# A change to a kernel

A Trainium2 kernel in raw Bass. Each change is traced through the code before it is run; then its result is given, and at the end why.

## The inputs

From the reference program:

~~~python
kernel_name = 'mk_adaln_d1_jaxref_r4_66eb12'
_drawn_inputs = setup_inputs
def setup_inputs(seed: int=0):
    np.random.seed(seed)
    _w = jnp.asarray
    def _L0_attn_setup():
        import jax, jax.numpy as jnp
        import numpy as np
        D_MODEL = 256
        N_HEADS = 16
        TOP_FACTOR = 5
        key = jax.random.key(seed)
        ks = jax.random.split(key, 9)
        B, L, D = (2, 1024, D_MODEL)
        s = 0.02
        return {'x': jax.random.normal(ks[0], (B, L, D), dtype=jnp.float32), 'Wq': jax.random.normal(ks[1], (D, D), dtype=jnp.float32) * s, 'bq': jnp.zeros((D,), dtype=jnp.float32), 'Wk': jax.random.normal(ks[2], (D, D), dtype=jnp.float32) * s, 'bk': jnp.zeros((D,), dtype=jnp.float32), 'Wv': jax.random.normal(ks[3], (D, D), dtype=jnp.float32) * s, 'bv': jnp.zeros((D,), dtype=jnp.float32), 'Wo': jax.random.normal(ks[4], (D, D), dtype=jnp.float32) * s, 'bo': jnp.zeros((D,), dtype=jnp.float32)}
    _L0_attn_in = _L0_attn_setup()
    def _L0_ffn_setup():
        import jax, jax.numpy as jnp
        import numpy as np
        H, F, E, TOPK = (256, 1024, 8, 2)
        B, S = (4, 256)
        key = jax.random.key(seed)
        ks = jax.random.split(key, 7)
        s_h = 1.0 / np.sqrt(H)
        s_f = 1.0 / np.sqrt(F)
        return {'x': jax.random.normal(ks[0], (B, S, H), dtype=jnp.float32), 'router_w': jax.random.uniform(ks[1], (H, E), jnp.float32, -s_h, s_h), 'router_b': jax.random.uniform(ks[2], (E,), jnp.float32, -s_h, s_h), 'w1': jax.random.uniform(ks[3], (E, H, F), jnp.float32, -s_h, s_h), 'b1': jax.random.uniform(ks[4], (E, F), jnp.float32, -s_h, s_h), 'w2': jax.random.uniform(ks[5], (E, F, H), jnp.float32, -s_f, s_f), 'b2': jax.random.uniform(ks[6], (E, H), jnp.float32, -s_f, s_f)}
    _L0_ffn_in = _L0_ffn_setup()
    _L0_c = _w((lambda *s: np.random.randn(*s).astype(np.float32) * 0.05)(2, 256))
    _L0_wmod = _w((lambda *s: np.random.randn(*s).astype(np.float32) * 0.05)(256, 6 * 256) * 256 ** (-0.5))
    _d = {'L0_attn_x': _L0_attn_in['x'], 'L0_attn_Wq': _L0_attn_in['Wq'], 'L0_attn_bq': _L0_attn_in['bq'], 'L0_attn_Wk': _L0_attn_in['Wk'], 'L0_attn_bk': _L0_attn_in['bk'], 'L0_attn_Wv': _L0_attn_in['Wv'], 'L0_attn_bv': _L0_attn_in['bv'], 'L0_attn_Wo': _L0_attn_in['Wo'], 'L0_attn_bo': _L0_attn_in['bo'], 'L0_ffn_router_w': _L0_ffn_in['router_w'], 'L0_ffn_router_b': _L0_ffn_in['router_b'], 'L0_ffn_w1': _L0_ffn_in['w1'], 'L0_ffn_b1': _L0_ffn_in['b1'], 'L0_ffn_w2': _L0_ffn_in['w2'], 'L0_ffn_b2': _L0_ffn_in['b2'], 'L0_c': _L0_c, 'L0_wmod': _L0_wmod}
    _x0 = _d['L0_attn_x']
    _d['L0_attn_x'] = jax.random.normal(jax.random.fold_in(jax.random.key(seed), 1), (2, 2048, 256), dtype=_x0.dtype)
    del _x0
    return _d
def setup_inputs(seed=0):
    import zlib
    import numpy as np
    out = dict(_drawn_inputs(seed))
    spreads = {'L0_attn_bq': (0.0, 0.8),
     'L0_attn_bk': (0.0, 2.0),
     'L0_attn_bv': (0.0, 0.8),
     'L0_attn_bo': (0.0, 0.321)}
    factors = {'L0_attn_Wq': 8.0,
     'L0_attn_Wk': 8.0,
     'L0_attn_Wv': 8.0,
     'L0_attn_Wo': 8.0,
     'L0_ffn_router_b': 6.604,
     'L0_ffn_b1': 26.458,
     'L0_ffn_b2': 8.0}
    for name, (base, spread) in spreads.items():
        noise = np.random.default_rng([zlib.crc32(name.encode()), seed]).standard_normal(out[name].shape)
        drawn = base * np.exp(spread * noise) if base else spread * noise
        out[name] = jnp.asarray(drawn.astype(out[name].dtype))
    for name, factor in factors.items():
        out[name] = (out[name] * factor).astype(out[name].dtype)
    return out
~~~

## The kernel

This version passes the check below. Parts that the changes do not touch are left out, as marked.

~~~python
from contextlib import ExitStack
import concourse.bass as bass
from concourse import mybir
F32 = mybir.dt.float32
BF16 = mybir.dt.bfloat16
F16 = mybir.dt.float16
I32 = mybir.dt.int32
U32 = mybir.dt.uint32
ALU = mybir.AluOpType
ACT = mybir.ActivationFunctionType
AX = mybir.AxisListType.X
P = 128
B, L, D = 2, 2048, 256
H = 16
HD = D // H
N = B * H
TPB = L // P
NT = B * TPB
# ... lines 19 to 21 left out
QT = -(-TOP // P)
# ... lines 23 to 25 left out
SEG = 4
# ... lines 27 to 30 left out
KR = TERMS * HD
E, F, TOPK = 8, 1024, 2
FB = F // P
# ... lines 34 to 40 stand in the diff
        return
    eng.wait_ge(sem, value)
def places(nc, own, block):
    sems = []
    def clear():
        nc.clear_and_free_semaphores(sems)
        nc.all_engine_barrier()
    def sem(name):
        sems.append(nc.alloc_semaphore(f"{block}_{name}"))
        return sems[-1]
# ... lines 51 to 54 left out
def pipeline(eng, stages, trips=NT):
    lag = len(stages) - 1
    def step(q, c):
        for s, stage in enumerate(stages):
            t = 4 * q + c - s
            if stage is None or isinstance(t, int) and not 0 <= t < trips:
                continue
            stage(t, (c - s) % 4)
# ... lines 63 to 73 left out
class Chain:
    def __init__(self, eng, sem, base=0):
        self.eng, self.sem, self.base, self.n = eng, sem, base, 0
    def __call__(self, ins):
        ins.then_inc(self.sem, 1)
        self.n += 1
        self.eng.wait_ge(self.sem, self.base + self.n)
def setup_block(nc, ctx, io, cst):
    with ExitStack() as own:
        sb, ps, sem = places(nc, own, "setup")
# ... lines 84 to 96 left out
        c_here, w_here, wq_here, x_here = sem("c_here"), sem("w_here"), sem("wq_here"), [sem(f"x_here{i}") for i in range(8)]
# ... lines 98 to 103 left out
        with nc.Block() as block:
            @block.sync
            def _(sp):
                with nc.allow_non_contiguous_dma(reason="512 elements of the conditioning vector"):
                    for k in range(KD):
                        sp.dma_start(c_in[:, k * B:(k + 1) * B], io["c"][:, k * P:(k + 1) * P].rearrange("b p -> p b")).then_inc(c_here, 16)
                for i in range(8):
                    sp.dma_start(x[:, 4 * i:4 * i + 4, :], xv[:, 4 * i:4 * i + 4, :]).then_inc(x_here[i], 16)
                sp.wait_ge(mod_done, 12)
                sp.dma_start(io["mod_d"], mod[:, :, :]).then_inc(mod_saved, 16)
                sp.wait_ge(mod_saved, 16)
            @block.scalar
            def _(act):
# ... lines 117 to 131 left out
            def _(pool):
                pool.memset(cst["zero"][:, :], 0.0)
                step = Chain(pool, g_step)
                pool.memset(cst["eps"][:, :], EPS).then_inc(const_done, 1)
                step(pool.memset(cst["ident"][:, :], 0.0))
                pool.affine_select(out=cst["ident"][:, :], in_=cst["ident"][:, :], compare_op=ALU.not_equal, fill=1.0,
                                   base=0, pattern=[[-1, P]], channel_multiplier=1).then_inc(const_done, 1)
                step(pool.memset(cst["identb"][:, :], 0.0))
                pool.affine_select(out=cst["identb"][:, :], in_=cst["identb"][:, :], compare_op=ALU.not_equal, fill=1.0,
                                   base=0, pattern=[[-1, P]], channel_multiplier=1).then_inc(const_done, 1)
            @block.tensor
            def _(pe):
# ... lines 144 to 160 left out
            def _(dve):
# ... lines 162 to 192 left out
def project_block(nc, ctx, io, cst):
    with ExitStack() as own:
        sb, ps, sem = places(nc, own, "project")
        R = 4
# ... lines 197 to 205 left out
        x_here = [sem(f"x_here{i}") for i in range(R)]
        v_step, xh_done, h_done, h_ps, ht_done = sem("v_step"), sem("xh_done"), sem("h_done"), sem("h_ps"), sem("ht_done")
        qkv_ps, y_done, v_done, part0_done, sq_done = sem("qkv_ps"), sem("y_done"), sem("v_done"), sem("part0_done"), sem("sq_done")
        rest_done, part1_done, part2_done, norm_done, cleared = sem("rest_done"), sem("part1_done"), sem("part2_done"), sem("norm_done"), sem("cleared")
# ... lines 210 to 218 left out
        with nc.Block() as block:
            @block.sync
            def _(sp):
                def load(t, c):
                    wait(sp, h_done, t - R + 1)
                    sp.dma_start(x[c][:, :], row_of(xv[bass.ds(t, 1)].rearrange("a p d -> p a d"), D)).then_inc(x_here[c], 16)
                def clear(t, c):
                    sp.dma_start(row_of(attn[bass.ds(t, 1)].rearrange("a p d -> p a d"), W), cst["zero"][:, 0:W]).then_inc(cleared, 16)
                pipeline(sp, [load, None, None, clear])
                sp.wait_ge(cleared, 16 * NT)
# ... lines 229 to 279 left out
            def _(pe):
# ... lines 281 to 295 left out
def select_block(nc, ctx, io, cst):
    with ExitStack() as own:
        sb, ps, sem = places(nc, own, "select")
# ... lines 299 to 312 left out
        same = sb("same", [P, P], F16)
        before = sb("before", [P, P], F16)
        p_n = ps("p_n", [P, SEGL], F32)
        p_c = ps("p_c", [P, 512], F32)
        p_t = [ps(f"p_t{i}", [P, P], F32) for i in range(SEG)]
# ... lines 318 to 322 left out
        with nc.Block() as block:
            @block.gpsimd
            def _(pool):
                step = Chain(pool, g_step)
                step(pool.memset(same[:, :], 0.0))
                for s in range(-SEG + 1, SEG):
                    step(pool.affine_select(out=same[:, :], in_=same[:, :], compare_op=ALU.not_equal, fill=1.0,
                                            base=s * N, pattern=[[-1, P]], channel_multiplier=1))
                step(pool.memset(before[:, :], 0.0))
                for s in range(1, SEG):
                    step(pool.affine_select(out=before[:, :], in_=before[:, :], compare_op=ALU.not_equal, fill=1.0,
                                            base=s * N, pattern=[[-1, P]], channel_multiplier=1))
                pool.iota(cst["slots"][:, :], [[1, TOPE]], base=0, channel_multiplier=0, allow_small_or_imprecise_dtypes=True).then_inc(const_done, 1)
            @block.tensor
            def _(pe):
# ... lines 338 to 356 left out
            def _(dve):
# ... lines 358 to 367 left out
                base = step.n
# ... lines 369 to 387 left out
                dve.scalar_tensor_tensor(out=gt[:, :], in0=nv[:, :], scalar=0.0, in1=gt[:, :], op0=ALU.add, op1=ALU.add, accum_out=cnt[:, 0:1]).then_inc(cnt_done, 1)
# ... lines 389 to 392 left out
                dve.tensor_scalar(hit[:, :], nv[:, :], -1.0, None, ALU.add).then_inc(pos_done, 1)
                dve.wait_ge(pos_ps, 1)
                pos = cst["pos"].rearrange("p (s j) n -> p s j n", s=SEG)
                for j in range(per_seg):
                    dve.tensor_copy(pos[:, :, j, :], p_t[j][:, :].rearrange("p (s n) -> p s n", s=SEG)).then_inc(v_step, 1)
                    step.n += 1
                dve.wait_ge(v_step, step.n)
def attend_block(nc, ctx, io, cst):
    with ExitStack() as own:
        sb, ps, sem = places(nc, own, "attend")
# ... lines 403 to 428 left out
        idx = [sb(f"idx{i}", [P, QT], U32) for i in range(2)]
# ... lines 430 to 438 left out
        vh_done, hot_done = sem("vh_done"), sem("hot_done")
        k_here, q_here = [sem(f"k_here{i}") for i in range(U)], [sem(f"q_here{i}") for i in range(U)]
        k_ps, k_done, gather_ps, q_done, ids_done = sem("k_ps"), sem("k_done"), sem("gather_ps"), sem("q_done"), sem("ids_done")
        a_ps, a_done, mpart_done, mrow_ps, mrow_done = sem("a_ps"), sem("a_done"), sem("mpart_done"), sem("mrow_ps"), sem("mrow_done")
# ... lines 443 to 450 stand in the diff
        def parts(n, i, s):
            return qk[:, i, bass.ds(n, 1), s, :, :].rearrange("p a r d -> p (a r d)")
        def qspan(c):
            return c * P, QTAIL if c == QT - 1 else P
        def steps(eng, run):
            for c in range(U):
                run(c, c)
            with eng.Fori(1, N // U - 1) as i:
                for c in range(U):
                    run(U * i + c, c)
            for c in range(U):
                run(N - U + c, c)
        def has(n):
            return not isinstance(n, int) or 0 <= n < N
        with nc.Block() as block:
            @block.sync
            def _(sp):
                def stack(n, u):
                    sp.wait_ge(k_done, KQ * (n + 1))
                    for at, r in STACK_K:
                        sp.dma_start(kt[u][at * HD:(at + 1) * HD, :], kt[u][r * HD:(r + 1) * HD, :]).then_inc(k_here[u], 16)
                    sp.wait_ge(q_done, n + 1)
                    for at, r, count in STACK_Q:
                        sp.dma_start(qt[u][at * HD:(at + count) * HD, :], qg[u][r * HD:(r + count) * HD, :]).then_inc(q_here[u], 16)
                steps(sp, stack)
            @block.gpsimd
            def _(pool):
# ... lines 478 to 487 left out
                for g in range(GRP):
                    step(pool.affine_select(out=fold[:, :], in_=fold[:, :], compare_op=ALU.not_equal, fill=1.0,
                                            base=-32 * g, pattern=[[-1, HD + 1]], channel_multiplier=1))
                step(pool.memset(idw[:, :], float(H)))
                pool.affine_select(out=idw[:, :], in_=idw[:, :], compare_op=ALU.not_equal, fill=float(P * H),
                                   base=-(KR + 1), pattern=[[0, 1]], channel_multiplier=1).then_inc(const_done, 1)
                def spread_v(n, u):
# ... lines 495 to 503 stand in the diff
                    for c in range(QT):
                        q0, q = qspan(c)
                        pool.indirect_dma_start(out=io["attn_d"], out_offset=bass.IndirectOffsetOnAxis(ap=idx[u % 2][0:q, c:c + 1], axis=0),
                                                in_=outs[u % 2][0:q, c, :], in_offset=None).then_inc(scattered[u % 2], 16)
# ... lines 508 to 510 left out
                def run(n, u):
                    if has(n + 3):
# ... lines 513 to 522 stand in the diff
            def _(dve):
                def one_hot(n, i0, i1):
                    if i0 == 0:
                        wait(dve, gather_ps, n)
                    for i in range(i0, i1):
                        dve.tensor_scalar(hot[:, i, :], cst["slots"][:, :], cst["pos"][:, i, bass.ds(n, 1)], None, ALU.is_equal).then_inc(hot_done, 1)
                def maximum(n, u, j):
                    c, k = divmod(j, L // CH)
                    dve.wait_ge(a_ps, NCH * n + j + 1)
                    if c < QT - 1:
                        dve.tensor_reduce(mxh[:, c, k:k + 1], p_a[(u + j) % 2][:, :], AX, ALU.max).then_inc(a_done, 1)
                    else:
                        dve.tensor_reduce(mxh[:, c, 0:1], p_a[(u + j) % 2][:, 0:KPIECE], AX, ALU.max).then_inc(a_done, 1)
                def minus_maximum(n):
                    dve.wait_ge(a_done, NCH * (n + 1))
# ... lines 538 to 549 left out
                def finish(n, u):
                    dve.wait_ge(out_ps, n + 1)
                    wait(dve, scattered[u % 2], 16 * QT * (n // 2))
# ... lines 553 to 559 left out
                    last.then_inc(out_done, 1)
# ... lines 561 to 586 left out
            def _(act):
# ... lines 588 to 590 left out
                def gathered(n, u):
# ... lines 592 to 624 left out
            def _(pe):
# ... lines 626 to 631 left out
                def gather(n, i0, i1):
                    if i0 == 0:
                        pe.wait_ge(k_done, KQ * (n + 1))
                    for i in range(i0, i1):
                        pe.wait_ge(hot_done, TPB * n + i + 1)
                        pe.matmul(p_m[0:3 * HD, 0:TOPE], parts(n, i, 0), hot[:, i, :], start=(i == 0), stop=(i == TPB - 1))
                        last = pe.matmul(p_m[KR:KR + 2, 0:TOPE], number[:, i, :], hot[:, i, :],
                                         start=(i == 0), stop=(i == TPB - 1), tile_position=(0, KR))
                    if i1 == TPB:
                        last.then_inc(gather_ps, 1)
# ... lines 642 to 727 left out
def route_block(nc, ctx, io, cst):
    with ExitStack() as own:
        sb, ps, sem = places(nc, own, "route")
# ... lines 731 to 742 left out
        at = [sb(f"at{i}", [P, D], F32) for i in range(2)]
        x2 = [sb(f"x2{i}", [P, D], F32) for i in range(4)]
# ... lines 745 to 751 left out
        p_t = [ps(f"p_t{i}", [P, 512], F32) for i in range(2)]
# ... lines 753 to 768 left out
        x2v = io["x2_d"].rearrange("(t p) d -> t p d", p=P)
        h2v = io["h2_d"].rearrange("(t p) d -> t p d", p=P)
# ... lines 771 to 779 left out
        with nc.Block() as block:
            @block.sync
            def _(sp):
# ... lines 783 to 790 left out
                def load(t, c):
# ... lines 792 to 804 left out
                def save(t, c):
                    sp.wait_ge(x2_done, t + 1)
                    sp.dma_start(x2v[bass.ds(t, 1)].rearrange("a p d -> (a p) d"), x2[c][:, :]).then_inc(x2_saved[c], 16)
# ... lines 808 to 815 left out
            def _(pe):
# ... lines 817 to 822 left out
                def turn(t, c):
# ... lines 824 to 848 left out
            def _(act):
# ... lines 850 to 863 left out
                def copy_h(t, c):
                    act.wait_ge(h2_ps, t + 1)
                    wait(act, l_ps, t - 1)
                    act.activation(h2t[c % 2][:, :], p_h[c % 2][:, 0:D], ACT.Copy).then_inc(h2t_done, 1)
                pipeline(act, [copy_at, None, deviation, None, copy_h])
            @block.gpsimd
            def _(pool):
# ... lines 871 to 874 left out
                def bias(t, c):
                    pool.wait_ge(xin_here[c], 16 * (t // 4 + 1))
                    pool.tensor_tensor(xin[c][:, :], xin[c][:, :], boga[:, bass.ds(t // TPB, 1), :].rearrange("p a d -> p (a d)"), ALU.add).then_inc(xb_done, 1)
                def modulate(t, c):
# ... lines 879 to 883 left out
                    pool.tensor_tensor(h2[c][:, :], xn[c % 2][:, :], row(t // TPB, 1), ALU.add).then_inc(h2_done, 1)
                pipeline(pool, [bias, None, None, modulate])
            @block.vector
            def _(dve):
                dve.wait_ge(const_here, 16 * (6 + E))
                def residual(t, c):
# ... lines 890 to 895 left out
                    dve.tensor_tensor(x2[c][:, :], x2[c][:, :], xin[c][:, :], ALU.add).then_inc(x2_done, 1)
                    dve.wait_ge(x2_done, t + 1)
                    one(dve.bn_stats(st[:, :], x2[c][:, :]))
                    dve.sem_inc(stats_turn, 1)
                    dve.bn_aggr(mv[c][:, :], st[:, :]).then_inc(mv_done, 1)
                def cut(t, c):
                    dve.wait_ge(whi_done, t + 1)
                    dve.scalar_tensor_tensor(out=wpart(t // 4, c, 1), in0=piece(c), scalar=WSCALE, in1=wpart(t // 4, c, 0),
                                             op0=ALU.mult, op1=ALU.subtract).then_inc(wlo_done, 1)
                def normal(t, c):
# ... lines 906 to 909 left out
                    dve.tensor_scalar(xn[c % 2][:, :], x2[c][:, :], mv[c][:, 0:1], rstd[c % 2][:, 0:1], ALU.subtract, ALU.mult).then_inc(xn_done, 1)
                def add_rb(t, c):
                    dve.wait_ge(l_ps, t + 1)
                    dve.tensor_tensor(logit[:, bass.ds(t, 1), :].rearrange("p a e -> p (a e)"), p_l[c % 2][:, 0:E], rb[:, :], ALU.add).then_inc(l_done, 1)
                pipeline(dve, [cut, residual, None, normal, None, add_rb])
        with ExitStack() as mine:
            sb, ps, sem = places(nc, mine, "slots")
# ... lines 917 to 923 left out
            keep, te, incl, excl = (sb(x_, [P, E, NT], F32) for x_ in ("keepf", "te", "incl", "excl"))
            ci = sb("ci", [P, E], I32)
            tl, ends, start, onesE = (sb(x_, [P, E], F32) for x_ in ("tl", "ends", "start", "onesE"))
            jt = sb("jt", [P, TILES, E], F32)
            et = sb("et", [P, TILES], F32)
# ... lines 929 to 953 stand in the diff
                    step(pool.memset(keep[:, :, 0], 0.0))
# ... lines 955 to 976 stand in the diff
                    act.activation(ex[:, :], dl[:, :], ACT.Exp).then_inc(ex_done, 1)
                @block.tensor
                def _(pe):
                    pe.wait_ge(const_done, 1)
                    pe.wait_ge(both_done, 1)
# ... lines 982 to 987 stand in the diff
                    wide = lambda a: a.unsqueeze(2).broadcast_to(SH)
                    dve.wait_ge(const_done, 1)
                    src = logit
                    for k in range(TOPK):
# ... lines 992 to 999 left out
                    dve.tensor_tensor(both[:, :, :], oh[0][:, :, :], oh[1][:, :, :], ALU.add).then_inc(both_done, 1)
# ... lines 1001 to 1010 left out
                    step(dve.tensor_tensor_scan(ends[:, :], onesE[:, :], tl[:, :], 0.0, ALU.mult, ALU.add))
                    step(dve.tensor_tensor(start[:, :], ends[:, :], tl[:, :], ALU.subtract))
                    step(dve.tensor_scalar(start[:, :], start[:, :], float(MT), None, ALU.mult))
                    step(dve.tensor_tensor(posn[:, :, :], pm[:, 0:NT * E].rearrange("p (t e) -> p t e", e=E), excl[:, :, :].rearrange("p e t -> p t e"), ALU.add))
                    step(dve.tensor_tensor(posn[:, :, :], posn[:, :, :], start[:, :].unsqueeze(1).broadcast_to(SH), ALU.add))
# ... lines 1016 to 1026 stand in the diff
                    step(dve.tensor_scalar(cst["expert"][:, :], et[:, :], float(E - 1), None, ALU.min))
                    dve.wait_ge(ex_done, 1)
                    g = cst["gate"]
                    step(dve.tensor_scalar(slot[:, :], ex[:, :], 1.0, None, ALU.add))
                    step(dve.reciprocal(g[:, :, 0], slot[:, :]))
                    step(dve.tensor_tensor(g[:, :, 1], ex[:, :], g[:, :, 0], ALU.mult))
def expert_block(nc, ctx, io, cst):
    with ExitStack() as own:
        sb, ps, sem = places(nc, own, "expert")
        XB = 2
        xs = [sb(f"xs{i}", [P, SUB, D], F32) for i in range(XB)]
# ... lines 1038 to 1042 left out
        ys = [sb(f"ys{i}", [P, SUB, D], F32) for i in range(2)]
        p_x = ps("p_x", [P, KD, MT], F32)
        p_1 = [ps(f"p_1{i}", [P, 2, MT], F32) for i in range(4)]
        p_2 = [ps(f"p_2{i}", [P, 512], F32) for i in range(2)]
        x_here, y_saved = [sem(f"x_here{i}") for i in range(XB)], [sem(f"y_saved{i}") for i in range(2)]
# ... lines 1048 to 1055 stand in the diff
            for j in range(3):
                body(j, j % 2)
            with eng.Fori(1, TILES // 2 - 1) as i:
                body(2 * i + 1, 1)
                body(2 * i + 2, 0)
            for j in (TILES - 2, TILES - 1):
                body(j, j % 2)
        def has(j):
# ... lines 1064 to 1087 stand in the diff
                        for k in range(KD):
                            last = pe.transpose(p_x[:, k, s * P:(s + 1) * P], xs[u][:, s, k * P:(k + 1) * P], cst["ident"][:, :])
                    last.then_inc(x_ps, 1)
# ... lines 1091 to 1103 left out
                def output(j, u, g, e):
                    s, half = divmod(g, 2)
                    if half == 0:
                        wait(pe, y_done, SUB * j + s - SUB + 1)
# ... lines 1108 to 1116 left out
                def body(j, u):
                    e = expert_of(pe, j)
                    before = expert_of(pe, j - 1) if has(j - 1) else None
                    for g in range(G):
                        hidden(j, u, g, e)
                        if has(j - 1):
                            output(j - 1, 1 - u, g, before)
                        if g == 1 and has(j + 1):
                            turn(j + 1, 1 - u)
# ... lines 1126 to 1130 left out
            def _(act):
                def high(j, u):
                    act.wait_ge(x_ps, j + 1)
                    wait(act, h_ps, G * (j - 1))
                    act.activation(xhi[u][:, :, :], p_x[:, :, :], ACT.Copy).then_inc(xhi_done, 1)
                def body(j, u):
                    e = expert_of(act, j)
                    for g in range(G):
                        act.wait_ge(h_ps, G * j + g + 1)
                        wait(act, hlo_done, G * j + g - 1)
                        for f in range(2):
                            act.activation(hr[g % 2][:, f, :], p_1[g][:, f, :], ACT.Relu, bias=cst["b1t"][:, bass.ds(e * FB + 2 * g + f, 1)],
                                           scale=1.0 / WSCALE).then_inc(relu_done, 1)
                        if g == 1 and has(j + 1):
                            high(j + 1, 1 - u)
# ... lines 1146 to 1148 left out
            def _(dve):
                def finish(j, u):
                    e = expert_of(dve, j)
# ... lines 1152 to 1164 stand in the diff
                        dve.tensor_copy(hhi[u][:, 2 * g:2 * g + 2, :], hr[g % 2][:, :, :]).then_inc(hhi_done, 1)
                        dve.wait_ge(hhi_done, G * j + g + 1)
                        dve.tensor_tensor(hlo[u][:, 2 * g:2 * g + 2, :], hr[g % 2][:, :, :], hhi[u][:, 2 * g:2 * g + 2, :], ALU.subtract).then_inc(hlo_done, 1)
                        if g == 1 and has(j + 1):
# ... lines 1169 to 1268 stand in the diff
        cst = dict(ident=sb("ident", [P, P], F32), identb=sb("identb", [P, P], BF16), eps=sb("eps", [P, 1], F32))
        with ExitStack() as att:
            sb = lambda name, shape, dt: att.enter_context(nc.sbuf_tensor(name, shape, dt))[:]
            cst.update(slots=sb("slots", [P, TOPE], F16), pos=sb("pos", [P, TPB, N], F32), zero=sb("zero", [P, B * L * D // (P * NT)], F32))
            with ExitStack() as pre:
# ... lines 1274 to 1278 left out
                cst.update(v=att.enter_context(nc.sbuf_tensor("v", [P, TPB, B, D], F32, side="right"))[:],
                           qk3=att.enter_context(nc.sbuf_tensor("qk3", [P, TPB * N * 6 * HD], BF16, side="right"))[:])
                project_block(nc, ctx, io, cst)
                select_block(nc, ctx, io, cst)
# ... lines 1283 to 1289 stand in the diff
        combine_block(nc, ctx, io, cst)
_INS = {"x": "L0_attn_x", "Wq": "L0_attn_Wq", "bq": "L0_attn_bq", "Wk": "L0_attn_Wk", "bk": "L0_attn_bk",
# ... lines 1292 to 1294 left out
def kernel(**inputs):
# ... lines 1296 to 1299 left out
    arrays, io = {}, {}
    for short, name in _INS.items():
        a = np.ascontiguousarray(inputs[name])
        arrays[f"in_{name}"] = a
        io[short] = nc.dram_tensor(f"in_{name}", a.shape, mybir.dt.from_np(a.dtype), kind="ExternalInput").ap()
    io["out"] = nc.dram_tensor("out_x", (B, L, D), F32, kind="ExternalOutput").ap()
# ... lines 1306 to 1308 left out
~~~

## The check

Each version is built for the chip and then run in the instruction-level simulator with its race detector on. The run must end, and the outputs must be finite and agree with the reference within bounds. A version can fail by a data race, a semaphore race, a deadlock, NaN or inf, wrong values, a read of memory that it has not written, or a refusal by the build. The simulator fills memory that was never written with NaN and refuses most reads of bytes that still belong to an earlier tile. The race detector takes semaphore waits and drains, with what follows from them, as order. Queue order serves between TensorE's matmuls and transposes, except in the row-tile case below; on another engine it does not order a compute instruction's write after an earlier compute instruction's read, whatever the distance. It also counts as data races, when nothing orders them, two engines on one PSUM bank and 32-partition quadrant, reads included; two matmuls from different row tiles of one tiling mode into one bank and quadrant; and two Pool instructions in which different Q7 cores both read or both write the same 16 partitions, the cores being counted from each operand's start partition. A wait on an engine's compute instruction covers its earlier compute instructions. Most reads of SBUF or PSUM bytes last written under another tensor's name are refused, padding included.

## Change 1, to the kernel above

~~~diff
--- before.py
+++ after.py
@@ -34,7 +34,8 @@
 MT = 256
 SUB = MT // P
 TILES = NT * P * TOPK // MT + E - 1
-ZW = TILES * MT * D // (N * P)
+COLS = TILES * SUB
+IDLE = TOPK * NT * P
 WSCALE = 256.0
 def wait(eng, sem, value):
     if isinstance(value, int) and value <= 0:
@@ -443,8 +444,6 @@
         b_ps, prob_done, pv_ps, pvs_done, out_ps, out_done = sem("b_ps"), sem("prob_done"), sem("pv_ps"), sem("pvs_done"), sem("out_ps"), sem("out_done")
         scattered, const_done, g_step, v_step, read_done = [sem("scattered0"), sem("scattered1")], sem("const_done"), sem("g_step"), sem("v_step"), sem("read_done")
         turn, ones_done = sem("turn"), sem("ones_done")
-        cleared = sem("cleared")
-        rows = io["xs_d"].rearrange("r d -> (r d)").rearrange("(n p c w) -> n p c w", p=P, c=3, w=ZW // 3)
         VSTEP = 7
         qk = cst["qk3"].rearrange("p (i n s r d) -> p i n s r d", n=N, s=2, r=3, d=HD)
         vn = cst["v"].rearrange("p i b (h d) -> p i (b h) d", h=H)
@@ -495,9 +494,6 @@
                     wait(pool, pv_ps, GRP * (n - U + 1))
                     pool.sem_inc(turn, 1)
                     pool.tensor_copy(vh[u][:, :, 0:HD], vn[:, :, bass.ds(n, 1), :].rearrange("p i a d -> p i (a d)")).then_inc(vh_done, 1)
-                def clear(n):
-                    pool.dma_start(rows[bass.ds(n, 1)].rearrange("a p c w -> (a p) c w"),
-                                   cst["zero"][:, 0:ZW // 3].unsqueeze(1).broadcast_to([P, 3, ZW // 3])).then_inc(cleared, 16)
                 def scatter(n, u):
                     pool.wait_ge(out_done, n + 1)
                     pool.sem_inc(turn, 1)
@@ -513,10 +509,8 @@
                         spread_v(n + 3, (u + 3) % U)
                     if has(n - 1):
                         scatter(n - 1, (u - 1) % U)
-                    clear(n)
                 steps(pool, run)
                 scatter(N - 1, U - 1)
-                pool.wait_ge(cleared, 16 * N)
                 for u in range(2):
                     pool.wait_ge(scattered[u], 16 * QT * N // 2)
             @block.vector
@@ -929,25 +923,38 @@
             slot = sb("slot", [P, NT], F32)
             ex = sb("ex", [P, NT], F32)
             dl = sb("dl", [P, NT], F32)
-            hrow = [sb(f"hrow{i}", [P, D], F32) for i in range(4)]
-            idc = [sb(f"idc{i}", [P, TOPK], U32) for i in range(4)]
+            wide2 = [P, NT, TOPK]
+            slots, lanef, colf, tilef, tokenf = (sb(x_, wide2, F32) for x_ in ("slots", "lanef", "colf", "tilef", "tokenf"))
+            coli = sb("coli", wide2, I32)
+            ramp = sb("ramp", [P, P], F32)
+            idle = sb("idle", [P, COLS], F32)
+            lane1 = [sb(f"lane1{i}", [P, TOPK, P], BF16) for i in range(4)]
+            col1 = [sb(f"col1{i}", [P, TOPK, 2 * COLS], BF16) for i in range(4)]
+            idf, gef = sb("idf", [P, COLS], F32), sb("gef", [P, COLS], F32)
+            p_id = p_t[1]
+            hot_done, id_ps = sem("hot_done"), sem("id_ps")
             pm = p_t[0]
             const_done, g_step, v_step, both_done, rank_ps, dl_done, ex_done, slots_done = (
                 sem("c_done"), sem("g_step2"), sem("v_step2"), sem("both_done"), sem("rank_ps"), sem("dl_done"), sem("ex_done"), sem("slots_done"))
-            hrow_here, scattered, turn_sem, idc_done = [sem(f"hrow_here{i}") for i in range(4)], [sem(f"scat{i}") for i in range(4)], sem("turn2"), sem("idc_done")
             SHIFT = MT.bit_length() - 1
             def quads(eng, stage):
                 for c in range(4):
                     stage(c, c)
-                with eng.Fori(1, NT // 4) as q:
+                with eng.Fori(1, NT // 4 - 1) as q:
                     for c in range(4):
                         stage(4 * q + c, c)
+                for c in range(4):
+                    stage(NT - 4 + c, c)
             with nc.Block() as block:
                 @block.gpsimd
                 def _(pool):
                     step = Chain(pool, g_step)
                     pool.iota(rev[:, :, :], [[0, NT], [-1, E]], base=E, channel_multiplier=0, allow_small_or_imprecise_dtypes=True)
                     pool.iota(jt[:, :, :], [[1, TILES], [0, E]], base=0, channel_multiplier=0, allow_small_or_imprecise_dtypes=True)
+                    pool.iota(ramp[:, :], [[1, P]], base=0, channel_multiplier=0, allow_small_or_imprecise_dtypes=True)
+                    pool.iota(idle[:, :], [[P, COLS]], base=IDLE + P, channel_multiplier=1, allow_small_or_imprecise_dtypes=True)
+                    pool.iota(tilef[:, :, :], [[1, NT], [NT, TOPK]], base=1, channel_multiplier=0, allow_small_or_imprecise_dtypes=True)
+                    pool.iota(tokenf[:, :, :], [[0, NT], [0, TOPK]], base=0, channel_multiplier=1, allow_small_or_imprecise_dtypes=True)
                     pool.memset(full[:, :], 1.0)
                     pool.memset(onesE[:, :], 1.0)
                     step(pool.memset(keep[:, :, :], 1.0))
@@ -955,22 +962,6 @@
                     step(pool.memset(upper[:, :], 0.0))
                     pool.affine_select(out=upper[:, :], in_=upper[:, :], compare_op=ALU.is_ge, fill=1.0, base=0,
                                        pattern=[[-1, P]], channel_multiplier=1).then_inc(const_done, 1)
-                    def scatter(t, c):
-                        pool.wait_ge(hrow_here[c], 16 * (t // 4 + 1))
-                        pool.wait_ge(idc_done, t + 1)
-                        pool.sem_inc(turn_sem, 1)
-                        for k in range(TOPK):
-                            pool.indirect_dma_start(out=io["xs_d"], out_offset=bass.IndirectOffsetOnAxis(ap=idc[c][:, k:k + 1], axis=0),
-                                                    in_=hrow[c][:, :], in_offset=None).then_inc(scattered[c], 16)
-                    quads(pool, scatter)
-                    for c in range(4):
-                        pool.wait_ge(scattered[c], 16 * TOPK * NT // 4)
-                @block.sync
-                def _(sp):
-                    def load(t, c):
-                        wait(sp, scattered[c], 16 * TOPK * (t // 4))
-                        sp.dma_start(hrow[c][:, :], h2v[bass.ds(t, 1)].rearrange("a p d -> (a p) d")).then_inc(hrow_here[c], 16)
-                    quads(sp, load)
                 @block.scalar
                 def _(act):
                     act.wait_ge(dl_done, 1)
@@ -982,6 +973,14 @@
                     flat = both[:, :, :].rearrange("p t e -> p (t e)")
                     pe.matmul(pm[:, 0:NT * E], upper[:, :], flat, start=True, stop=True)
                     pe.matmul(pm[:, NT * E:2 * NT * E], full[:, :], flat, start=True, stop=True).then_inc(rank_ps, 1)
+                    def place(t, c):
+                        pe.wait_ge(hot_done, t + 1)
+                        first, final = isinstance(t, int) and t == 0, isinstance(t, int) and t == NT - 1
+                        for k in range(TOPK):
+                            last = pe.matmul(p_id[:, 0:2 * COLS], lane1[c][:, k, :], col1[c][:, k, :],
+                                             start=(first and k == 0), stop=(final and k == TOPK - 1))
+                        last.then_inc(id_ps, 1)
+                    quads(pe, place)
                 @block.vector
                 def _(dve):
                     step = Chain(dve, v_step)
@@ -1016,11 +1015,31 @@
                     for k in range(TOPK):
                         step(dve.tensor_tensor(w[:, :, :], posn[:, :, :], oh[k][:, :, :], ALU.mult))
                         step(dve.tensor_reduce(slot[:, :], w[:, :, :], AX, ALU.add))
-                        step(dve.tensor_copy(cst["slot"][:, :, k], slot[:, :]))
-                    def copy_idx(t, c):
-                        wait(dve, scattered[c], 16 * TOPK * (t // 4))
-                        dve.tensor_copy(idc[c][:, :], cst["slot"][:, bass.ds(t, 1), :].rearrange("p a k -> p (a k)")).then_inc(idc_done, 1)
-                    quads(dve, copy_idx)
+                        step(dve.tensor_copy(slots[:, :, k], slot[:, :]))
+                    step(dve.tensor_copy(coli[:, :, :], slots[:, :, :]))
+                    step(dve.tensor_scalar(coli[:, :, :], coli[:, :, :], P.bit_length() - 1, None, ALU.arith_shift_right))
+                    step(dve.tensor_copy(colf[:, :, :], coli[:, :, :]))
+                    step(dve.scalar_tensor_tensor(out=lanef[:, :, :], in0=colf[:, :, :], scalar=-float(P), in1=slots[:, :, :], op0=ALU.mult, op1=ALU.add))
+                    def one_hots(t, c):
+                        wait(dve, id_ps, t - 3)
+                        at = lambda a, k: a[:, bass.ds(t, 1), k]
+                        for k in range(TOPK):
+                            dve.tensor_scalar(lane1[c][:, k, :], ramp[:, :], at(lanef, k), None, ALU.is_equal)
+                            dve.tensor_scalar(col1[c][:, k, 0:COLS], ramp[:, 0:COLS], at(colf, k), at(tokenf, k), ALU.is_equal, ALU.mult)
+                            last = dve.tensor_scalar(col1[c][:, k, COLS:2 * COLS], ramp[:, 0:COLS], at(colf, k), at(tilef, k), ALU.is_equal, ALU.mult)
+                        last.then_inc(hot_done, 1)
+                    quads(dve, one_hots)
+                    dve.wait_ge(id_ps, NT)
+                    code = p_id[:, COLS:2 * COLS]
+                    step(dve.tensor_scalar(idf[:, :], code, float(P), -float(P), ALU.mult, ALU.add))
+                    step(dve.tensor_tensor(idf[:, :], idf[:, :], p_id[:, 0:COLS], ALU.add))
+                    step(dve.scalar_tensor_tensor(out=gef[:, :], in0=code, scalar=0.0, in1=idle[:, :], op0=ALU.is_equal, op1=ALU.mult))
+                    step(dve.tensor_tensor(gef[:, :], gef[:, :], idf[:, :], ALU.add))
+                    step(dve.tensor_copy(cst["drop"][:, :], gef[:, :]))
+                    step(dve.tensor_scalar(gef[:, :], idf[:, :], float(NT * P), -float(NT * P), ALU.is_ge, ALU.mult))
+                    step(dve.tensor_tensor(gef[:, :], gef[:, :], idf[:, :], ALU.add))
+                    step(dve.tensor_scalar(gef[:, :], gef[:, :], 0.0, None, ALU.max))
+                    step(dve.tensor_copy(cst["take"][:, :], gef[:, :]))
                     tall = [P, TILES, E]
                     step(dve.tensor_tensor(jt[:, :, :], jt[:, :, :], ends[:, :].unsqueeze(1).broadcast_to(tall), ALU.is_ge))
                     step(dve.tensor_reduce(et[:, :], jt[:, :, :], AX, ALU.add))
@@ -1048,8 +1067,9 @@
         x_ps, xhi_done, xlo_done, h_ps, relu_done, hhi_done, hlo_done, y_ps, y_done = (
             sem("x_ps"), sem("xhi_done"), sem("xlo_done"), sem("h_ps"), sem("relu_done"), sem("hhi_done"), sem("hlo_done"), sem("y_ps"), sem("y_done"))
         G = FB // 2
-        xsv = io["xs_d"].rearrange("(j s p) d -> j p s d", p=P, s=SUB)
-        ysv = io["ys_d"].rearrange("(j s p) d -> j p s d", p=P, s=SUB)
+        take = [sb(f"take{i}", [P, SUB], U32) for i in range(2)]
+        drop = [sb(f"drop{i}", [P, SUB], U32) for i in range(2)]
+        take_done, turn = sem("take_done"), sem("turn")
         def expert_of(eng, j):
             return eng.value_load(cst["expert"][0:1, bass.ds(j, 1)], min_val=0, max_val=E - 1)
         def steps(eng, body):
@@ -1064,24 +1084,36 @@
             return not isinstance(j, int) or 0 <= j < TILES
         assert TILES % 2 == 1
         with nc.Block() as block:
-            @block.sync
-            def _(sp):
-                def load(j, u):
-                    wait(sp, x_ps, j - 1)
-                    sp.dma_start(xs[u][:, :, :], xsv[bass.ds(j, 1)].rearrange("a p s d -> (a p) s d")).then_inc(x_here[u], 16)
-                steps(sp, load)
             @block.gpsimd
             def _(pool):
-                def save(j, u):
+                def gather(j, u):
+                    pool.wait_ge(take_done, j + 1)
+                    wait(pool, x_ps, j - 1)
+                    pool.sem_inc(turn, 1)
+                    for s in range(SUB):
+                        pool.indirect_dma_start(out=xs[u][:, s, :], out_offset=None, in_=io["h2_d"],
+                                                in_offset=bass.IndirectOffsetOnAxis(ap=take[u][:, s:s + 1], axis=0)).then_inc(x_here[u], 16)
+                def scatter(j, u):
                     pool.wait_ge(y_done, SUB * (j + 1))
-                    pool.dma_start(ysv[bass.ds(j, 1)].rearrange("a p s d -> (a p) s d"), ys[u][:, :, :]).then_inc(y_saved[u], 16)
-                steps(pool, save)
-                pool.wait_ge(y_saved[0], 16 * (TILES + 1) // 2)
-                pool.wait_ge(y_saved[1], 16 * (TILES // 2))
+                    pool.sem_inc(turn, 1)
+                    for s in range(SUB):
+                        pool.indirect_dma_start(out=io["ys_d"], out_offset=bass.IndirectOffsetOnAxis(ap=drop[u][:, s:s + 1], axis=0),
+                                                in_=ys[u][:, s, :], in_offset=None).then_inc(y_saved[u], 16)
+                gather(0, 0)
+                gather(1, 1)
+                def body(j, u):
+                    if has(j + 2):
+                        gather(j + 2, u)
+                    if has(j - 1):
+                        scatter(j - 1, 1 - u)
+                steps(pool, body)
+                scatter(TILES - 1, 0)
+                pool.wait_ge(y_saved[0], 16 * SUB * ((TILES + 1) // 2))
+                pool.wait_ge(y_saved[1], 16 * SUB * (TILES // 2))
             @block.tensor
             def _(pe):
                 def turn(j, u):
-                    pe.wait_ge(x_here[u], 16 * ((j - u) // 2 + 1))
+                    pe.wait_ge(x_here[u], 16 * SUB * ((j - u) // 2 + 1))
                     wait(pe, xhi_done, j)
                     wait(pe, xlo_done, j)
                     for s in range(SUB):
@@ -1152,13 +1184,19 @@
                     for s in range(SUB):
                         dve.wait_ge(y_ps, SUB * j + s + 1)
                         if s == 0:
-                            wait(dve, y_saved[u], 16 * ((j - u) // 2))
+                            wait(dve, y_saved[u], 16 * SUB * ((j - u) // 2))
+                            dve.tensor_copy(drop[u][:, :], cst["drop"][:, bass.ds(SUB * j, SUB)])
                         b2 = cst["b2"][:, bass.ds(e, 1), :].rearrange("p a n -> p (a n)")
                         dve.scalar_tensor_tensor(out=ys[u][:, s, :], in0=p_2[s][:, 0:D], scalar=1.0 / WSCALE, in1=b2, op0=ALU.mult, op1=ALU.add).then_inc(y_done, 1)
+                def rows_of(j, u):
+                    wait(dve, x_here[u], 16 * SUB * ((j - u) // 2))
+                    dve.tensor_copy(take[u][:, :], cst["take"][:, bass.ds(SUB * j, SUB)]).then_inc(take_done, 1)
                 def low(j, u):
                     dve.wait_ge(xhi_done, j + 1)
                     dve.tensor_tensor(xlo[u][:, :, :], p_x[:, :, :], xhi[u][:, :, :], ALU.subtract).then_inc(xlo_done, 1)
                 def body(j, u):
+                    if has(j + 2):
+                        rows_of(j + 2, u)
                     for g in range(G):
                         dve.wait_ge(relu_done, FB * j + 2 * g + 2)
                         wait(dve, y_ps, SUB * (j - 1))
@@ -1169,100 +1207,74 @@
                             low(j + 1, 1 - u)
                     if has(j - 1):
                         finish(j - 1, 1 - u)
+                rows_of(0, 0)
+                rows_of(1, 1)
                 low(0, 0)
                 steps(dve, body)
                 finish(TILES - 1, 0)
 def combine_block(nc, ctx, io, cst):
     with ExitStack() as own:
         sb, ps, sem = places(nc, own, "combine")
-        R = 4
-        got = [[sb(f"got{c}{k}", [P, D], F32) for k in range(TOPK)] for c in range(R)]
-        idc = [sb(f"idx{i}c", [P, TOPK], U32) for i in range(R)]
-        x2 = [sb(f"x2c{i}", [P, D], F32) for i in range(R)]
-        s1 = [sb(f"s1{i}", [P, D], F32) for i in range(R)]
-        out = [sb(f"out{i}", [P, D], F32) for i in range(R)]
-        idc_done, turn_sem, x2_here, gathered = sem("idc_done3"), sem("turn3"), [sem(f"x2_here{i}") for i in range(R)], [sem(f"gathered{i}") for i in range(R)]
-        s1_done, s2_done, s3_done, out_done, stored = sem("s1_done"), sem("s2_done"), sem("s3_done"), sem("out_done3"), [sem(f"stored{i}") for i in range(R)]
-        x2v = io["x2_d"].rearrange("(t p) d -> t p d", p=P)
-        outv = io["out"].rearrange("b (t p) d -> (b t) p d", p=P)
-        def quads(eng, stage):
-            for c in range(R):
-                stage(c, c)
-            with eng.Fori(1, NT // R) as q:
-                for c in range(R):
-                    stage(R * q + c, c)
+        R, PT = 4, 2
+        pairs = NT // PT
+        ya, yb, x2, out = ([sb(f"{x_}{i}", [P, PT, D], F32) for i in range(R)] for x_ in ("ya", "yb", "x2", "out"))
+        here, stored = [sem(f"here{i}") for i in range(R)], [sem(f"stored{i}") for i in range(R)]
+        x2_here = [sem(f"x2_here{i}") for i in range(R)]
+        a_done, sum_done, gb_done, out_done = sem("a_done"), sem("sum_done"), sem("gb_done"), sem("out_done")
+        pair = lambda a: a.rearrange("(t c p) d -> t p c d", p=P, c=PT)
+        x2v = pair(io["x2_d"])
+        yv = pair(io["ys_d"][0:IDLE, :])
+        outv = io["out"].rearrange("b (t c p) d -> (b t) p c d", p=P, c=PT)
+        at = lambda v, t: v[bass.ds(t, 1)].rearrange("a p c d -> (a p) c d")
         with nc.Block() as block:
             @block.sync
             def _(sp):
                 def load(t, c):
+                    wait(sp, gb_done, t - R + 1)
+                    sp.dma_start(ya[c][:, :, :], at(yv, t)).then_inc(here[c], 16)
+                    sp.dma_start(yb[c][:, :, :], at(yv, t + pairs)).then_inc(here[c], 16)
                     wait(sp, out_done, t - R + 1)
-                    sp.dma_start(x2[c][:, :], x2v[bass.ds(t, 1)].rearrange("a p d -> (a p) d")).then_inc(x2_here[c], 16)
-                quads(sp, load)
-            @block.gpsimd
-            def _(pool):
-                def gather(t, c):
-                    pool.wait_ge(idc_done, t + 1)
-                    wait(pool, s2_done, t - R + 1)
-                    pool.sem_inc(turn_sem, 1)
-                    for k in range(TOPK):
-                        pool.indirect_dma_start(out=got[c][k][:, :], out_offset=None, in_=io["ys_d"],
-                                                in_offset=bass.IndirectOffsetOnAxis(ap=idc[c][:, k:k + 1], axis=0)).then_inc(gathered[c], 16)
-                quads(pool, gather)
+                    sp.dma_start(x2[c][:, :, :], at(x2v, t)).then_inc(x2_here[c], 16)
+                pipeline(sp, [load], pairs)
             @block.scalar
             def _(act):
                 def scale(t, c):
-                    act.wait_ge(gathered[c], 16 * TOPK * (t // R + 1))
-                    wait(act, s3_done, t - R + 1)
-                    act.activation(s1[c][:, :], got[c][0][:, :], ACT.Copy, scale=cst["gate"][:, bass.ds(t, 1), 0]).then_inc(s1_done, 1)
+                    act.wait_ge(here[c], 32 * (t // R + 1))
+                    for u in range(PT):
+                        last = act.activation(ya[c][:, u, :], ya[c][:, u, :], ACT.Copy, scale=cst["gate"][:, bass.ds(PT * t + u, 1), 0])
+                    last.then_inc(a_done, 1)
                 def store(t, c):
                     act.wait_ge(out_done, t + 1)
-                    act.dma_start(outv[bass.ds(t, 1)].rearrange("a p d -> (a p) d"), out[c][:, :]).then_inc(stored[c], 16)
-                scale(0, 0)
-                scale(1, 1)
-                for t in range(2, R):
-                    scale(t, t)
-                    store(t - 2, t - 2)
-                with act.Fori(1, NT // R) as q:
-                    for c in range(R):
-                        scale(R * q + c, c)
-                        store(R * q + c - 2, (c - 2) % R)
-                for t in range(NT - 2, NT):
-                    store(t, t % R)
+                    act.dma_start(at(outv, t), out[c][:, :, :]).then_inc(stored[c], 16)
+                pipeline(act, [scale, None, store], pairs)
                 for c in range(R):
-                    act.wait_ge(stored[c], 16 * NT // R)
+                    act.wait_ge(stored[c], 16 * pairs // R)
             @block.vector
             def _(dve):
-                def idx(t, c):
-                    wait(dve, gathered[c], 16 * TOPK * (t // R))
-                    dve.tensor_copy(idc[c][:, :], cst["slot"][:, bass.ds(t, 1), :].rearrange("p a k -> p (a k)")).then_inc(idc_done, 1)
                 def add_up(t, c):
+                    dve.wait_ge(a_done, t + 1)
+                    for u in range(PT):
+                        last = dve.scalar_tensor_tensor(out=ya[c][:, u, :], in0=yb[c][:, u, :], scalar=cst["gate"][:, bass.ds(PT * t + u, 1), 1],
+                                                        in1=ya[c][:, u, :], op0=ALU.mult, op1=ALU.add)
+                    last.then_inc(sum_done, 1)
+                def times_gb(t, c):
                     wait(dve, stored[c], 16 * (t // R))
-                    dve.wait_ge(s1_done, t + 1)
-                    dve.scalar_tensor_tensor(out=s1[c][:, :], in0=got[c][1][:, :], scalar=cst["gate"][:, bass.ds(t, 1), 1], in1=s1[c][:, :],
-                                             op0=ALU.mult, op1=ALU.add).then_inc(s2_done, 1)
-                    dve.wait_ge(s2_done, t + 1)
-                    gb = cst["mod2"][:, bass.ds(t // TPB, 1), 3 * D:4 * D].rearrange("p a d -> p (a d)")
-                    dve.tensor_tensor(out[c][:, :], s1[c][:, :], gb, ALU.mult).then_inc(s3_done, 1)
-                    dve.wait_ge(x2_here[c], 16 * (t // R + 1))
-                    dve.wait_ge(s3_done, t + 1)
-                    dve.tensor_tensor(out[c][:, :], out[c][:, :], x2[c][:, :], ALU.add).then_inc(out_done, 1)
-                for c in range(R):
-                    idx(c, c)
-                for c in range(R):
-                    add_up(c, c)
-                    idx(R + c, c)
-                with dve.Fori(1, NT // R - 1) as q:
-                    for c in range(R):
-                        add_up(R * q + c, c)
-                        idx(R * q + R + c, c)
-                for t in range(NT - R, NT):
-                    add_up(t, t % R)
+                    dve.wait_ge(sum_done, t + 1)
+                    gb = cst["mod2"][:, bass.ds(t // (TPB // PT), 1), 3 * D:4 * D].broadcast_to([P, PT, D])
+                    dve.tensor_tensor(out[c][:, :, :], ya[c][:, :, :], gb, ALU.mult).then_inc(gb_done, 1)
+                pipeline(dve, [add_up, times_gb], pairs)
+            @block.gpsimd
+            def _(pool):
+                def add_x2(t, c):
+                    pool.wait_ge(gb_done, t + 1)
+                    pool.wait_ge(x2_here[c], 16 * (t // R + 1))
+                    pool.tensor_tensor(out[c][:, :, :], out[c][:, :, :], x2[c][:, :, :], ALU.add).then_inc(out_done, 1)
+                pipeline(pool, [None, add_x2], pairs)
 def build_program(nc, io):
     with ExitStack() as ctx:
         sb = lambda name, shape, dt: ctx.enter_context(nc.sbuf_tensor(name, shape, dt))[:]
         io["attn_d"] = nc.dram_tensor("attn_d", (B * L * H, HD), F32).ap()
-        io["xs_d"] = nc.dram_tensor("xs_d", (TILES * MT, D), F32).ap()
-        io["ys_d"] = nc.dram_tensor("ys_d", (TILES * MT, D), F32).ap()
+        io["ys_d"] = nc.dram_tensor("ys_d", (IDLE + COLS * P, D), F32).ap()
         io["x2_d"] = nc.dram_tensor("x2_d", (B * L, D), F32).ap()
         io["h2_d"] = nc.dram_tensor("h2_d", (B * L, D), F32).ap()
         io["mod_d"] = nc.dram_tensor("mod_d", (P, B, 6 * D), F32).ap()
@@ -1283,7 +1295,7 @@
             attend_block(nc, ctx, io, cst)
         sb = lambda name, shape, dt: ctx.enter_context(nc.sbuf_tensor(name, shape, dt))[:]
         cst.update(mod2=sb("mod2", [P, B, 4 * D], F32), b1t=sb("b1t", [P, E * FB], F32), b2=sb("b2", [P, E, D], F32),
-                   slot=sb("slot_u", [P, NT, TOPK], U32), gate=sb("gate", [P, NT, TOPK], F32), expert=sb("expert", [P, TILES], I32),
+                   take=sb("take", [P, COLS], U32), drop=sb("drop", [P, COLS], U32), gate=sb("gate", [P, NT, TOPK], F32), expert=sb("expert", [P, TILES], I32),
                    w1=sb("w1", [P, E, KD, 2, F], F16), w2=sb("w2", [P, E, FB, 2, D], F16))
         route_block(nc, ctx, io, cst)
         expert_block(nc, ctx, io, cst)
~~~

### Trace

1. Hunks in order.
   - Constants: `ZW` goes; `COLS = TILES*SUB` and `IDLE = TOPK*NT*P` come.
   - Attend: `clear`, `cleared` and `rows` go.
   - Slots stage: `hrow`, `idc` and the xs scatter go. New are `slots, lanef, colf, tilef, tokenf, coli, ramp, idle, lane1, col1, idf, gef`, `p_id = p_t[1]`, `hot_done` and `id_ps`; `quads` gets a static tail.
   - Expert: plain load and save become an indirect gather from `h2_d` and a scatter to `ys_d`, with `take`, `drop`, `take_done`, `turn`.
   - Combine: rewritten on pairs of tiles with `pipeline`.
   - Build: `xs_d` goes, `ys_d` grows, `slot_u` becomes `take` and `drop`.

2. Sizes. NT=32, MT=256, SUB=2, TILES=32+7=39, COLS=78, IDLE=8192. `ys_d` has 8192+9984=18176 rows. `p_id[:, 0:2*COLS]` is 156 fp32 columns, inside one 2 KiB bank.

3. Attend: did anything lean on `clear`? Its only wait was `pool.wait_ge(cleared, 16 * N)`, and its data only filled `xs_d`, which no longer exists. The `scattered` waits stay. `cst["zero"]` keeps its project use. Nothing is left dangling in the printed lines.

4. Pool constants of the slots stage. The new iotas come before `const_done`, which sits on the last affine_select, and DVE waits `const_done` first; a wait on that instruction covers the earlier ones. All start at partition 0, so cores keep their own partitions. The largest `idle` value is 8320+77*128+127=18303, exact in fp32.

5. Arithmetic of the inversion. Slot s gives col = s>>7 (`P.bit_length() - 1` = 7) on an int32 copy, and `lanef` = s-128*col. The old `SHIFT` shows an integer shift was already in this block. In `col1`, tokenf is at most 127 and tilef = 1+t+32k is at most 64; both are exact in bf16. Each slot belongs to one token, so each PSUM cell sums at most one nonzero product. A code of 1+t+32k gives `idf` = 128*(t+32k)+token, in 0..8191. An empty cell gives -128.

6. Outputs from it. For empty cells, `drop` = idle-128 = 8192+128*col+lane, at most 18175, inside `ys_d`. For full cells the idle term is 0. `take` subtracts 4096 where idf>=4096 and clamps -128 to 0, so it lies in 0..4095, inside `h2_d`. Every drop is distinct, so a scatter has no duplicate destination, as the Trainium skill's DMA page requires of indices in one DMA.

7. The accumulation. `start=(first and k == 0)` holds once, at t=0; the other 63 matmuls use start=False on the same 128 lanes and 156 columns. By the Trainium skill's PSUM page, the first clears the bits of its bank and the rest add. Could `pm` suffer? It is `p_t[0]`, another tensor filling another bank of 512 fp32, so DVE reads of `pm` do not meet PE writes of `p_id`.

8. The hot ring. DVE t=0..3 skip the wait; t=4 waits `id_ps`>=1, so PE has read `lane1[0]` and `col1[0]`; t=31 waits 28, which is t=27 on ring slot 3. PE waits `hot_done`>=t+1, put on the sixth DVE instruction of the turn. Fori covers 4..27 and the tail 28..31. Scalar pairs colf/tokenf and colf/tilef are both fp32. `dve.wait_ge(id_ps, NT)` comes before the reads, and each later DVE line passes through `step`. Each instruction has at most one PSUM tensor: `code` goes with `idle`, `p_id[:, 0:COLS]` with `idf`. These are legal operands.

9. Expert gather. `rows_of(0,0)` and `rows_of(1,1)` raise `take_done` to 2. In DVE body 0, rows_of(2,0) waits `x_here[0]`>=32, both DMAs of tile 0, before rewriting `take[0]`. Pool gather(2,0) needs take_done 3 and `x_ps`>=1, so PE has finished `xs[0]`. At j=38 the wait is 32*19=608, the gathers of tiles 0..36. Can two rounds mix on one semaphore? Gather(j+2) starts only after take_done j+3, which follows the wait on gather j, and after x_ps j+1, which follows PE's own wait.

10. Layout: tile j, subtile s, lane p holds slot 256j+128s+p, column 2j+s. `bass.ds(SUB * j, SUB)` takes exactly those two columns, and transposes read `xs[u][:, s, ...]`, so rows match experts. Empty lanes now compute on row 0, finite, and go to idle rows.

11. Expert scatter. `drop[u]` is copied after `y_saved[u]` reaches 32*((j-u)//2), hence after scatter j-2, and before the two `y_done` increments that Pool waits for. Final counts: even tiles 20, 32*20=640 = `16*SUB*((TILES+1)//2)`; odd tiles 19, 608. Both match.

12. Does the single Pool queue deadlock? Pool body j: gather(j+2) needs DVE's start of body j and PE's turn(j), issued in PE body j-1. Then scatter(j-1) needs finish(j-1), at the end of DVE body j. DVE body j needs low(j+1), hence gather(j+1), issued in Pool body j-1 before scatter(j-2); its finish needs scatter(j-3), from Pool body j-2. All point backwards, so the cycle stays open. Inside the PE function `turn` is a local function; Pool sees the semaphore.

13. Combine addresses. `yv` has 32 blocks of 256 rows; block t is choice 0 of token tiles 2t and 2t+1, block t+16 is choice 1 (row 4096+256t). `outv` has 2*8=16 blocks; the batch index t//8 is right for 16 tiles per batch. `gate` is read at 2t+u.

14. Combine order. `here[c]` gains 32 per round and ACT waits 32*(t//4+1), which covers yb; DVE inherits that through `a_done`. load(4) waits `gb_done`>=1, after add_up(0) and times_gb(0) have read ya and yb, then `out_done`>=1 for x2. times_gb(4) waits `stored[0]`>=16 before rewriting out. Pool waits `gb_done` and x2; the store waits `out_done`. Last: 4 stores per ring slot, 64 = `16 * pairs // R`. store(t-4) sits behind scale(t-2) on ACT, which needs only gb_done t-5, so no cycle. Part of `pipeline` is left out; its printed step honours `trips`.

15. Space: combine grows from about 20 to 32 KiB beside roughly 146 KiB of weights and tables, well under 208. The slots stage grows about 3.5 KiB net; its full total cannot be formed.

16. Weighing: no fault was followed to a failure. The riskiest new access is the rewrite of `take[u]` beside an indirect gather in flight, closed by `wait(dve, x_here[u], 16 * SUB * ((j - u) // 2))`. What remains open is only in unprinted lines. The forecast is that the version passes.

Verdict before the run: it passes the check (chance of passing: 84 in 100).

### Result

The version passed the check.

## Why change 1 passed

A near version failed with a data race:

~~~text
RaceCondition: Single-core race (core 0)
WRITE(ys_d) without proper synchronization with prior op WRITE(ys_d) that updates expert_y_saved1 to 208, but this WRITE only waited on expert_y_saved1 >= 192 since its last clear or decrement (668 increments before that are not counted). Both are SDMA packets (numbered per (queue, engine) ring, over the whole run, in the order their producers registered them): prior is packet #188 on SWDGE queue 0 (qPoolDynamic) engine 6; current is packet #189 on SWDGE queue 0 (qPoolDynamic) engine 6: same ring (engine 6), but no packet from #188 up to (not including) #189 carries DMB or WB, and a bit on the [cut]
[cut]
~~~

From that version to this one (the hunks that bear on the fault; one other is left out):

~~~diff
--- before.py
+++ after.py
@@ -928,5 +928,5 @@
             coli = sb("coli", wide2, I32)
             ramp = sb("ramp", [P, P], F32)
-            idle = sb("idle", [P, 1], F32)
+            idle = sb("idle", [P, COLS], F32)
             lane1 = [sb(f"lane1{i}", [P, TOPK, P], BF16) for i in range(4)]
             col1 = [sb(f"col1{i}", [P, TOPK, 2 * COLS], BF16) for i in range(4)]
@@ -953,5 +953,5 @@
                     pool.iota(jt[:, :, :], [[1, TILES], [0, E]], base=0, channel_multiplier=0, allow_small_or_imprecise_dtypes=True)
                     pool.iota(ramp[:, :], [[1, P]], base=0, channel_multiplier=0, allow_small_or_imprecise_dtypes=True)
-                    pool.iota(idle[:, :], [[0, 1]], base=IDLE + P, channel_multiplier=1, allow_small_or_imprecise_dtypes=True)
+                    pool.iota(idle[:, :], [[P, COLS]], base=IDLE + P, channel_multiplier=1, allow_small_or_imprecise_dtypes=True)
                     pool.iota(tilef[:, :, :], [[1, NT], [NT, TOPK]], base=1, channel_multiplier=0, allow_small_or_imprecise_dtypes=True)
                     pool.iota(tokenf[:, :, :], [[0, NT], [0, TOPK]], base=0, channel_multiplier=1, allow_small_or_imprecise_dtypes=True)
@@ -1034,5 +1034,5 @@
                     step(dve.tensor_scalar(idf[:, :], code, float(P), -float(P), ALU.mult, ALU.add))
                     step(dve.tensor_tensor(idf[:, :], idf[:, :], p_id[:, 0:COLS], ALU.add))
-                    step(dve.tensor_scalar(gef[:, :], code, 0.0, idle[:, 0:1], ALU.is_equal, ALU.mult))
+                    step(dve.scalar_tensor_tensor(out=gef[:, :], in0=code, scalar=0.0, in1=idle[:, :], op0=ALU.is_equal, op1=ALU.mult))
                     step(dve.tensor_tensor(gef[:, :], gef[:, :], idf[:, :], ALU.add))
                     step(dve.tensor_copy(cst["drop"][:, :], gef[:, :]))
@@ -1275,5 +1275,5 @@
         sb = lambda name, shape, dt: ctx.enter_context(nc.sbuf_tensor(name, shape, dt))[:]
         io["attn_d"] = nc.dram_tensor("attn_d", (B * L * H, HD), F32).ap()
-        io["ys_d"] = nc.dram_tensor("ys_d", (IDLE + P, D), F32).ap()
+        io["ys_d"] = nc.dram_tensor("ys_d", (IDLE + COLS * P, D), F32).ap()
         io["x2_d"] = nc.dram_tensor("x2_d", (B * L, D), F32).ap()
         io["h2_d"] = nc.dram_tensor("h2_d", (B * L, D), F32).ap()
~~~

The easiest place to break is the padding rows of `ys_d`. `scatter` issues one indirect DMA per `s`, with no wait between the two. Nothing orders their writes, so they are safe only if their destination rows differ.

The skill's DMA page states the rule: two DMAs through the same engine are not ordered, and only the completion semaphore orders them.

In this version `idle` is a `[P, COLS]` table, and an empty slot goes to row 8192+128*col+lane. Full slots take rows 0..8191, one per token and choice. All 9984 drop entries are therefore distinct, and `ys_d` has 18176 rows to hold them.

The near version had `idle` of `[P, 1]`. An empty slot in lane p then went to row 8192+p whatever its column, so two scatters with the same lane empty wrote the same row.

Its message fits. `expert_y_saved1` rises by 16 per scatter, so 208 is the thirteenth, the `s=0` scatter of tile 13. The bound 192 is what `finish(13, 1)` waits for, `16 * SUB * 6`. The pair is likely the two scatters of tile 13; the message names no tile. Combine reads only `io["ys_d"][0:IDLE, :]`, so an effect on the values is not shown; that was not run.

On a chip. No chip run of this version is shown, and a pass in the simulator leaves that open.

The trace in hindsight. The forecast was right. Step 6 decided it: it derived 8192+128*col+lane and "Every drop is distinct". It applied this only to indices within one DMA, not to the unordered pair of scatters. Step 16 ranked `take[u]` riskiest and did not name the scatters.

Step 14 is false in "needs only gb_done t-5": the load for that scale also sits behind the previous load's `out_done` wait on the SP queue, at t-6; no cycle follows.

Step 15 is false in "about 3.5 KiB net": 7528 bytes added less 4128 removed is 3400 bytes, about 3.3 KiB.

Step 5 leaned on the left-out use of `SHIFT`, and step 14 on the partly unprinted `pipeline`. The result settles for the simulator the space total left open in step 15.

To carry over. When plain stores become indirect scatters, check that dummy rows for empty slots differ within one DMA, and that they also differ between DMAs in flight or that a wait or an explicit drain separates those DMAs.
